# A change to a kernel

A Trainium2 kernel in raw Bass. Each change is traced through the code before it is run; then its result is given, and at the end why.

## The inputs

From the reference program:

~~~python
kernel_name = 'mk_sandwich_d1_jaxref_r8_e17496'
_drawn_inputs = setup_inputs
def setup_inputs(seed: int=0):
    np.random.seed(seed)
    _w = jnp.asarray
    def _L0_attn_setup():
        import math
        import jax, jax.numpy as jnp
        import numpy as np
        N_HEADS = 16
        D_EMBED = 128
        key = jax.random.key(seed)
        ks = jax.random.split(key, 5)
        b, l, d = (2, 256, D_EMBED)
        return {'x': jax.random.normal(ks[0], (b, l, d), dtype=jnp.float32), 'w_in': jax.random.normal(ks[1], (3 * d, d), dtype=jnp.float32) * 0.02, 'b_in': jax.random.normal(ks[2], (3 * d,), dtype=jnp.float32) * 0.02, 'w_out': jax.random.normal(ks[3], (d, d), dtype=jnp.float32) * 0.02, 'b_out': jax.random.normal(ks[4], (d,), dtype=jnp.float32) * 0.02}
    _L0_attn_in = _L0_attn_setup()
    def _L0_ffn_setup():
        import jax, jax.numpy as jnp
        import numpy as np
        E = 8
        K = 2
        D = 128
        H = 342
        B, S = (2, 256)
        def _moe_forward(x, centroid, Wg, bg, W1, b1, W2, b2):
            T = x.shape[0] * x.shape[1]
            xs = x.reshape(T, D)
            d2 = jnp.sum(xs * xs, axis=-1, keepdims=True) + jnp.sum(centroid * centroid, axis=-1)[None, :] - 2.0 * (xs @ centroid.T)
            dist = jnp.sqrt(jnp.maximum(d2, 1e-12))
            w, sel = jax.lax.top_k(dist, K)
            w = jax.nn.softmax(w.astype(jnp.float32), axis=1).astype(x.dtype)
            we = jnp.zeros((T, E), dtype=x.dtype).at[jnp.arange(T)[:, None], sel].add(w)
            out = jnp.zeros_like(xs)
            for e in range(E):
                h = jax.nn.silu(xs @ Wg[e] + bg[e]) * (xs @ W1[e] + b1[e])
                out = out + we[:, e:e + 1] * (h @ W2[e] + b2[e])
            return out.reshape(x.shape)
        key = jax.random.key(seed)
        ks = jax.random.split(key, 9)
        scale = 0.02
        return {'x': jax.random.normal(ks[0], (B, S, D), dtype=jnp.float32), 'centroid': jax.random.normal(ks[1], (E, D), dtype=jnp.float32), 'Wg': jax.random.normal(ks[2], (E, D, H), dtype=jnp.float32) * scale, 'bg': jnp.zeros((E, H), dtype=jnp.float32), 'W1': jax.random.normal(ks[3], (E, D, H), dtype=jnp.float32) * scale, 'b1': jnp.zeros((E, H), dtype=jnp.float32), 'W2': jax.random.normal(ks[4], (E, H, D), dtype=jnp.float32) * scale, 'b2': jnp.zeros((E, D), dtype=jnp.float32)}
    _L0_ffn_in = _L0_ffn_setup()
    _d = {'L0_attn_x': _L0_attn_in['x'], 'L0_attn_w_in': _L0_attn_in['w_in'], 'L0_attn_b_in': _L0_attn_in['b_in'], 'L0_attn_w_out': _L0_attn_in['w_out'], 'L0_attn_b_out': _L0_attn_in['b_out'], 'L0_ffn_centroid': _L0_ffn_in['centroid'], 'L0_ffn_Wg': _L0_ffn_in['Wg'], 'L0_ffn_bg': _L0_ffn_in['bg'], 'L0_ffn_W1': _L0_ffn_in['W1'], 'L0_ffn_b1': _L0_ffn_in['b1'], 'L0_ffn_W2': _L0_ffn_in['W2'], 'L0_ffn_b2': _L0_ffn_in['b2']}
    _x0 = _d['L0_attn_x']
    _d['L0_attn_x'] = jax.random.normal(jax.random.fold_in(jax.random.key(seed), 1), (8, 256, 128), dtype=_x0.dtype)
    del _x0
    return _d
def setup_inputs(seed=0):
    import zlib
    import numpy as np
    out = dict(_drawn_inputs(seed))
    spreads = {'L0_ffn_bg': (0.0, 0.293), 'L0_ffn_b1': (0.0, 0.282), 'L0_ffn_b2': (0.0, 0.1)}
    factors = {}
    for name, (base, spread) in spreads.items():
        noise = np.random.default_rng([zlib.crc32(name.encode()), seed]).standard_normal(out[name].shape)
        drawn = base * np.exp(spread * noise) if base else spread * noise
        out[name] = jnp.asarray(drawn.astype(out[name].dtype))
    for name, factor in factors.items():
        out[name] = (out[name] * factor).astype(out[name].dtype)
    return out
~~~

## The kernel

This version passes the check below. Parts that the changes do not touch are left out, as marked.

~~~python
import concourse.bass as bass
from concourse import mybir
from contextlib import ExitStack
def need(eng, sem, value):
    if isinstance(value, int) and value <= 0:
        return
    eng.wait_ge(sem, value)
def sandwich_layer(nc, x, w_qk, b_qk, w_v, b_v, w_o, b_o, cent, wg, bg, w1, b1, w2, b2, parts, head_rows,
                   ident_in, iota_in, out):
    fp32, fp32r, u32 = mybir.dt.float32, mybir.dt.float32r, mybir.dt.uint32
    ALU, ACT, AX = mybir.AluOpType, mybir.ActivationFunctionType, mybir.AxisListType
    NB, L, D = x.shape
    T = L // 128
    E, _, H = wg.shape
    HC = 3
    HP = H // HC
# ... lines 17 to 23 stand in the diff
    LAST = NB - 1
    ctx = ExitStack()
    with ctx:
        def sb(name, shape, dt=fp32):
            return ctx.enter_context(nc.sbuf_tensor(name, shape, dt))
        def sem(name):
            return ctx.enter_context(nc.semaphore(name))
        ident = sb("ident", [128, 128])
        iota = sb("iota", [128, T, E])
        part_sel = sb("part_sel", [128, 4])
        head_sel = sb("head_sel", [128, 4])
        wqk_sb = sb("wqk_sb", [128, QK, 128])
        bqk_raw = sb("bqk_raw", [128, QK])
# ... lines 37 to 45 left out
        w_raw = [sb(f"w_raw{i}", [128, E, H]) for i in range(2)]
        w_hi = [sb(f"w_hi{i}", [128, E, H], fp32r) for i in range(2)]
        w_lo = [sb(f"w_lo{i}", [128, E, H], fp32r) for i in range(2)]
        bg_sb = sb("bg_sb", [HP, E, HC])
        b1_sb = sb("b1_sb", [HP, E, HC])
        w2_sb = sb("w2_sb", [HP + 1, E, HC, D])
        half_pow = sb("half_pow", [128, T, E])
# ... lines 53 to 55 left out
        xnT = sb("xnT", [128, L])
        y_qk = sb("y_qk", [128, QK, L])
        y_sign = sb("y_sign", [128, QK, L], fp32r)
# ... lines 59 to 65 stand in the diff
        opt = sb("opt", [128, T, D])
        optT = sb("optT", [128, L])
        attn = sb("attn", [128, T, D])
        attn_n = sb("attn_n", [128, T, D])
        x1 = sb("x1", [128, 2, T, D])
# ... lines 71 to 78 left out
        dist_sq = sb("dist_sq", [128, T, E])
        dist = sb("dist", [128, T, E])
# ... lines 81 to 90 left out
        silu = sb("silu", [HP, 2, HC, L])
# ... lines 92 to 94 left out
        acc_n = sb("acc_n", [128, T, D])
        spare = sb("spare", [128, 1])
        out_sb = sb("out_sb", [128, 2, T, D])
        stats = {k: sb(f"stats_{k}", [128, T, 6]) for k in ("in", "attn", "mid", "moe")}
        mean_var = {k: sb(f"mean_var_{k}", [128, T, 2]) for k in ("in", "attn", "mid", "moe")}
        var_eps = {k: sb(f"var_eps_{k}", [128, T]) for k in ("in", "attn", "mid", "moe")}
        rstd = {k: sb(f"rstd_{k}", [128, T]) for k in ("in", "attn", "mid", "moe")}
        psum = ctx.enter_context(nc.psum_tensor("psum", [128, 8, 512], fp32))
# ... lines 103 to 118 stand in the diff
        cent_ps_ready = sem("cent_ps_ready")
        cent_norm_done = sem("cent_norm_done")
        w_hi_done = sem("w_hi_done")
        w_lo_done = sem("w_lo_done")
# ... lines 123 to 126 left out
        xnT_ready = sem("xnT_ready")
        qk_ps = sem("qk_ps")
        qk_read = sem("qk_read")
        sign_ready = sem("sign_ready")
        part_ready = sem("part_ready")
        q_head_ready = sem("q_head_ready")
        v_ps = sem("v_ps")
        v_ready = sem("v_ready")
        scores_ready = sem("scores_ready")
        max_ready = sem("max_ready")
        exp_done = sem("exp_done")
# ... lines 138 to 149 left out
        x2T_ready = sem("x2T_ready")
# ... lines 151 to 153 left out
        dot_read = sem("dot_read")
        dist_step = sem("dist_step")
        dist_sq_ready = sem("dist_sq_ready")
        dist_ready = sem("dist_ready")
# ... lines 158 to 161 left out
        we_step = sem("we_step")
        we_ready = sem("we_ready")
        gu_ps = sem("gu_ps")
        silu_done = sem("silu_done")
        h_ready = sem("h_ready")
        y_ps = sem("y_ps")
        y_w_ready = sem("y_w_ready")
# ... lines 169 to 175 stand in the diff
            stage(1, 1)
            with eng.Fori(1, NB // 2 - 1) as r:
                stage(2 * r, 0)
                stage(2 * r + 1, 1)
            for s in range(NB - 2, NB + 2):
                stage(s, s % 2)
        def kind(s):
            if not isinstance(s, int):
                return True, True, True
            return s < NB, 1 <= s <= NB, s >= 2
# ... lines 186 to 207 stand in the diff
                need(sp, x1_ready, b - 1)
                sp.dma_start(x_sb[:, par, :, :],
                             x[bass.ds(b, 1), :, :].rearrange("b (t p) d -> p (b t) d", p=128)).then_inc(x_in[par], 16)
# ... lines 211 to 228 stand in the diff
                for t in range(T):
                    last = nc.tensor.transpose(bank[:, t * 128:(t + 1) * 128], rows[:, t, :], ident[:, :])
                last.then_inc(done, 1)
            def project_transpose(b):
                need(pe, xn_ready, b + 1)
                transpose_rows(misc[0], xn, xnT_ps)
            def project_qk(b, i):
                pe.wait_ge(qk_read, 8 * b + 2 * (i - 1)) if i >= 2 else None
                for n in range(2):
                    last = nc.tensor.matmul(misc[(i + 1) % 2][:, n * L:(n + 1) * L], wqk_sb[:, 2 * i + n, :],
                                            xnT[:, :], start=True, stop=True)
                last.then_inc(qk_ps, 1)
            def project_v(b):
                pe.wait_ge(qk_read, 8 * b + 8)
                for t in range(T):
# ... lines 244 to 262 stand in the diff
                if e == 0:
                    pe.wait_ge(h_ready, E * b + E)
                if e % 2 == 0 and e >= 4:
                    pe.wait_ge(y_w_ready, (E // 2) * b + e // 2 - 1)
                for t in range(T):
                    for c in range(HC):
                        k = HP + (c == 0)
                        last = nc.tensor.matmul(y_bank(e // 2)[:, ((e % 2) * T + t) * D:((e % 2) * T + t + 1) * D],
                                                h_sb[0:k, e, c, t * 128:(t + 1) * 128], w2_sb[0:k, e, c, :],
                                                start=(c == 0), stop=(c == HC - 1))
# ... lines 273 to 283 stand in the diff
                for c in range(HC):
# ... lines 285 to 291 stand in the diff
                last.then_inc(gu_ps, 1)
# ... lines 293 to 333 stand in the diff
                            pe.wait_ge(qk_read, 8 * (s + 1) + 6)
                        else:
                            pe.wait_ge(dot_read, s)
                        pe.wait_ge(opt_ready, s + 1)
                        transpose_rows(misc[1], opt, optT_ps)
                    if e == 3 and has_proj:
                        project_v(s + 1)
                    if e == 4 and has_scores:
                        pe.wait_ge(optT_ready, s + 1)
                        for t in range(T):
# ... lines 344 to 360 stand in the diff
            def evacuate_xnT(b):
                act.wait_ge(xnT_ps, b + 1)
                need(act, v_ps, b)
                nc.scalar.activation(xnT[:, :], misc[0][:, 0:L], ACT.Copy).then_inc(xnT_ready, 1)
            def evacuate_qk(b, i):
                act.wait_ge(qk_ps, 4 * b + i + 1)
                if i == 0:
                    need(act, part_ready, 2 * b)
                for n in range(2):
# ... lines 370 to 383 stand in the diff
                if e >= 2:
                    act.wait_ge(h_ready, E * b + e - 1)
# ... lines 386 to 430 stand in the diff
            def ln_stats(k, src, b):
                step, n = ln_step[k], 5
# ... lines 433 to 439 left out
                nc.vector.tensor_scalar(var_eps[k][:, :], mean_var[k][:, :, 1], EPS, None, ALU.add).then_inc(step, 1)
            def ln_scale(k, dst, src, b, done):
                dve.wait_ge(ln_rstd[k], b + 1)
                for t in range(T):
                    last = nc.vector.tensor_scalar(dst[:, t, :], src[:, t, :], mean_var[k][:, t, 0:1],
                                                   rstd[k][:, t:t + 1], ALU.subtract, ALU.mult)
                last.then_inc(done, 1)
            def norm_input_stats(b, par):
                dve.wait_ge(x_in[par], 16 * ((b - par) // 2 + 1) if isinstance(b, int) else (b - par) * 8 + 16)
                ln_stats("in", x_sb[:, par, :, :], b)
            def norm_input(b, par):
# ... lines 451 to 464 stand in the diff
            def take_v(b):
                dve.wait_ge(v_ps, b + 1)
# ... lines 467 to 478 stand in the diff
                dve.wait_ge(att_w_done, b + 1)
                dve.wait_ge(v_ready, b + 1)
                need(dve, optT_ps, b)
                nc.vector.tensor_tensor(opt[:, :, :].rearrange("p t (h d) -> p (t h) d", d=HD),
                                        v_sb[:, :, :].rearrange("p t (h d) -> p (t h) d", d=HD),
                                        att_w[:, :].unsqueeze(2).to_broadcast([128, T * NH, HD]),
                                        ALU.mult).then_inc(opt_ready, 1)
            def take_attn(b):
                dve.wait_ge(attn_ps, b + 1)
                nc.vector.tensor_tensor(attn[:, :, :], misc[1][:, 0:T * D].rearrange("p (t d) -> p t d", t=T),
                                        bo_sb[:, :].unsqueeze(1).to_broadcast([128, T, D]), ALU.add).then_inc(attn_ready, 1)
                dve.wait_ge(attn_ready, b + 1)
                ln_stats("attn", attn, b)
# ... lines 492 to 497 stand in the diff
            def norm_mid(b, par):
                need(dve, x2T_ps, b)
                ln_scale("mid", x2, x1[:, par, :, :], b, x2_ready)
                dve.wait_ge(x2_ready, b + 1)
                need(dve, dist_step, 2 * b)
                for t in range(T):
                    last = nc.vector.scalar_tensor_tensor(x2_junk[:, t, :], x2[:, t, :], 1.0, x2[:, t, :],
                                                          ALU.mult, ALU.mult, accum_out=x2_norm[:, t:t + 1])
                last.then_inc(x2_norm_done, 1)
            def split_x2(b):
                dve.wait_ge(x2T_ready, b + 1)
# ... lines 509 to 513 left out
            def square_distance(b):
                dve.wait_ge(dot_ps, b + 1)
                dve.wait_ge(x2_norm_done, b + 1)
                nc.vector.scalar_tensor_tensor(dot_d[:, :, :], misc[1][:, 0:T * E].rearrange("p (t e) -> p t e", t=T),
                                               -2.0, cent_norm[:, :, :], ALU.mult, ALU.add).then_inc(dot_read, 1)
# ... lines 519 to 523 left out
            def route(b, par):
                dve.wait_ge(dist_ready, b + 1)
                nc.vector.memset(spare[:, :], 0.0)
                for t in range(T):
                    nc.vector.max(top[:, t, :], dist[:, t, :]).then_inc(route_step, 1)
                dve.wait_ge(route_step, 6 * b + 2)
                nc.vector.tensor_tensor(delta[:, par, :], top[:, :, 1], top[:, :, 0], ALU.subtract).then_inc(delta_ready, 1)
                for t in range(T):
                    nc.vector.max_index(top_idx[:, t, :], top[:, t, :], dist[:, t, :]).then_inc(route_step, 1)
                dve.wait_ge(route_step, 6 * b + 4)
                nc.vector.tensor_copy(top_idf[:, :, :], top_idx[:, :, 0:2]).then_inc(route_step, 1)
                dve.wait_ge(route_step, 6 * b + 5)
                for k in range(2):
                    last = nc.vector.tensor_tensor(pick[:, par, k, :, :], iota[:, :, :],
                                                   top_idf[:, :, k:k + 1].to_broadcast([128, T, E]), ALU.is_equal)
                last.then_inc(route_step, 1)
            def expert_weights(b, par):
                dve.wait_ge(e_delta_ready, b + 1)
                nc.vector.tensor_scalar(den[:, :], e_delta[:, :], 1.0, None, ALU.add).then_inc(we_step, 1)
                dve.wait_ge(we_step, 4 * b + 1)
                nc.vector.reciprocal(w_top[:, 0, :], den[:, :]).then_inc(we_step, 1)
                dve.wait_ge(we_step, 4 * b + 2)
                nc.vector.tensor_tensor(w_top[:, 1, :], e_delta[:, :], w_top[:, 0, :], ALU.mult).then_inc(we_step, 1)
                dve.wait_ge(we_step, 4 * b + 3)
                dve.wait_ge(route_step, 6 * b + 6)
                for k in range(2):
                    last = nc.vector.tensor_tensor(w_pick[:, k, :, :], pick[:, par, k, :, :],
                                                   w_top[:, k, :].unsqueeze(2).to_broadcast([128, T, E]), ALU.mult)
                last.then_inc(we_step, 1)
# ... lines 553 to 571 stand in the diff
                                        .to_broadcast([128, 2 * T, D]),
                                        ALU.mult).then_inc(y_w_ready, 1)
# ... lines 574 to 648 stand in the diff
            def ln_root(k, b):
                pool.wait_ge(ln_step[k], 5 * b + 5)
                nc.gpsimd.tensor_tensor(rstd[k][:, :], var_eps[k][:, :], rsqrt_pow[:, :], ALU.pow).then_inc(ln_rstd[k], 1)
# ... lines 652 to 667 stand in the diff
                        pool.wait_ge(acc_step, (E - 1) * b + 2 * pair - 1 + a)
                        nc.gpsimd.tensor_tensor(acc[:, :], acc[:, :], ya[a], ALU.add).then_inc(acc_step, 1)
            def stage(s, par):
# ... lines 671 to 692 stand in the diff
            nc.gpsimd.memset(h_sb[:, :, 0, :], 1.0).then_inc(fills, 1)
# ... lines 694 to 699 stand in the diff
def kernel(L0_attn_x, L0_attn_w_in, L0_attn_b_in, L0_attn_w_out, L0_attn_b_out, L0_ffn_centroid, L0_ffn_Wg, L0_ffn_bg,
           L0_ffn_W1, L0_ffn_b1, L0_ffn_W2, L0_ffn_b2):
# ... lines 702 to 716 left out
    iota = np.tile(np.arange(experts, dtype=np.float32), (128, 2, 1))
# ... lines 718 to 737 left out
~~~

## The check

Each version is built for the chip and then run in the instruction-level simulator with its race detector on. The run must end, and the outputs must be finite and agree with the reference within bounds. A version can fail by a data race, a semaphore race, a deadlock, NaN or inf, wrong values, a read of memory that it has not written, or a refusal by the build. The simulator fills memory that was never written with NaN and refuses most reads of bytes that still belong to an earlier tile. The race detector takes semaphore waits and drains, with what follows from them, as order. Queue order serves between TensorE's matmuls and transposes, except in the row-tile case below; on another engine it does not order a compute instruction's write after an earlier compute instruction's read, whatever the distance. It also counts as data races, when nothing orders them, two engines on one PSUM bank and 32-partition quadrant, reads included; two matmuls from different row tiles of one tiling mode into one bank and quadrant; and two Pool instructions in which different Q7 cores both read or both write the same 16 partitions, the cores being counted from each operand's start partition. A wait on an engine's compute instruction covers its earlier compute instructions. Most reads of SBUF or PSUM bytes last written under another tensor's name are refused, padding included.

## Change 1, to the kernel above

~~~diff
--- before.py
+++ after.py
@@ -17,7 +17,7 @@
     NH = 16
     HD = D // NH
     G = 4
-    SG = T * G
+    NU = NH * T // 2
     QK = 2 * G
     SCALE = float(HD) ** -0.5
     EPS = 1e-5
@@ -59,7 +59,7 @@
         qk_part = sb("qk_part", [128, QK, L], fp32r)
         q_head = sb("q_head", [128, G, 4, L], fp32r)
         v_sb = sb("v_sb", [128, T, D])
-        neg_max = sb("neg_max", [128, SG, 4])
+        neg_max = sb("neg_max", [128, NU, 2])
         row_sum = sb("row_sum", [128, T * NH])
         rec_sum = sb("rec_sum", [128, T * NH])
         att_w = sb("att_w", [128, T * NH])
@@ -103,16 +103,20 @@
         misc = [psum[:, 6, :], psum[:, 7, :]]
         def gu_bank(e):
             return psum[:, 3 * (e % 2):3 * (e % 2) + 3, :].rearrange("p a b -> p (a b)")
-        def score_bank(g):
-            return psum[:, 2 * (g % 2):2 * (g % 2) + 2, :].rearrange("p a b -> p (a b)")
+        UP_AT = (4, 5, 3)
+        def score_bank(u):
+            return psum[:, (0, 1, 3, 4)[u % 4], :]
         def y_bank(pair):
-            return psum[:, 4 + pair % 2, :]
+            return psum[:, 2 + 3 * (pair % 2), :]
         consts_in = sem("consts_in")
+        ident_in_sem = sem("ident_in_sem")
+        qk_w_in = sem("qk_w_in")
         proj_w_in = sem("proj_w_in")
-        moe_w_in = sem("moe_w_in")
+        w_raw_in = [sem("w_gate_in"), sem("w_up_in")]
+        moe_b_in = sem("moe_b_in")
         moe_w2_in = sem("moe_w2_in")
         x_in = [sem("x_in0"), sem("x_in1")]
-        out_sent = [sem("out_sent0"), sem("out_sent1")]
+        out_sent = sem("out_sent")
         fills = sem("fills")
         bqk_scaled = sem("bqk_scaled")
         cent_sq_done = sem("cent_sq_done")
@@ -169,7 +173,7 @@
         acc_step = sem("acc_step")
         acc_n_ready = sem("acc_n_ready")
         out_ready = sem("out_ready")
-        N_CONST, N_PROJ, N_MOE, N_W2 = 4 * 16, 7 * 16, 4 * 16, 2 * 16
+        N_CONST, N_QK, N_PROJ, N_MOE, N_W2 = 3 * 16, 2 * 16, 5 * 16, 2 * 16, 2 * 16
         block = ctx.enter_context(nc.Block())
         def stages(eng, stage):
             stage(0, 0)
@@ -186,22 +190,22 @@
         @block.sync
         def _(sp):
             sp.dma_start(x_sb[:, 0, :, :], x[0].rearrange("(t p) d -> p t d", p=128)).then_inc(x_in[0], 16)
-            sp.dma_start(ident[:, :], ident_in).then_inc(consts_in, 16)
+            sp.dma_start(ident[:, :], ident_in).then_inc(ident_in_sem, 16)
+            sp.dma_start(wqk_sb[:, :, :], w_qk).then_inc(qk_w_in, 16)
+            sp.dma_start(bqk_raw[:, :], b_qk).then_inc(qk_w_in, 16)
             sp.dma_start(part_sel[:, :], parts).then_inc(consts_in, 16)
             sp.dma_start(head_sel[:, :], head_rows).then_inc(consts_in, 16)
-            sp.dma_start(wqk_sb[:, :, :], w_qk).then_inc(proj_w_in, 16)
-            sp.dma_start(bqk_raw[:, :], b_qk).then_inc(proj_w_in, 16)
+            sp.dma_start(iota[:, :, :], iota_in).then_inc(consts_in, 16)
             sp.dma_start(wv_sb[:, :], w_v).then_inc(proj_w_in, 16)
             sp.dma_start(bv_sb[:, :], b_v).then_inc(proj_w_in, 16)
             sp.dma_start(x_sb[:, 1, :, :], x[1].rearrange("(t p) d -> p t d", p=128)).then_inc(x_in[1], 16)
             sp.dma_start(wo_sb[:, :], w_o).then_inc(proj_w_in, 16)
             sp.dma_start(bo_sb[:, :], b_o).then_inc(proj_w_in, 16)
             sp.dma_start(cent_sb[:, :], cent).then_inc(proj_w_in, 16)
-            sp.dma_start(iota[:, :, :], iota_in).then_inc(consts_in, 16)
-            sp.dma_start(w_raw[0][:, :, :], wg.rearrange("e d h -> d e h")).then_inc(moe_w_in, 16)
-            sp.dma_start(w_raw[1][:, :, :], w1.rearrange("e d h -> d e h")).then_inc(moe_w_in, 16)
-            sp.dma_start(bg_sb[:, :, :], bg).then_inc(moe_w_in, 16)
-            sp.dma_start(b1_sb[:, :, :], b1).then_inc(moe_w_in, 16)
+            sp.dma_start(w_raw[0][:, :, :], wg.rearrange("e d h -> d e h")).then_inc(w_raw_in[0], 16)
+            sp.dma_start(w_raw[1][:, :, :], w1.rearrange("e d h -> d e h")).then_inc(w_raw_in[1], 16)
+            sp.dma_start(bg_sb[:, :, :], bg).then_inc(moe_b_in, 16)
+            sp.dma_start(b1_sb[:, :, :], b1).then_inc(moe_b_in, 16)
             sp.dma_start(w2_sb[0:HP, :, :, :], w2.rearrange("e (c p) d -> p e c d", p=HP)).then_inc(moe_w2_in, 16)
             sp.dma_start(w2_sb[HP:HP + 1, :, 0, :], b2.rearrange("(a e) d -> a e d", a=1)).then_inc(moe_w2_in, 16)
             def load(b, par):
@@ -211,18 +215,18 @@
             def store(b, par):
                 need(sp, out_ready, b + 1)
                 sp.dma_start(out[bass.ds(b, 1), :, :].rearrange("b (t p) d -> p (b t) d", p=128),
-                             out_sb[:, par, :, :]).then_inc(out_sent[par], 16)
+                             out_sb[:, par, :, :]).then_inc(out_sent, 16)
             load(2, 0)
             with sp.Fori(1, NB // 2 - 1) as r:
                 load(2 * r + 1, 1)
                 store(2 * r - 2, 0)
+                sp.wait_ge(out_sent, 16 * (2 * r - 1))
                 load(2 * r + 2, 0)
                 store(2 * r - 1, 1)
             load(LAST, 1)
             for b in range(NB - 4, NB):
                 store(b, b % 2)
-            sp.wait_ge(out_sent[0], 16 * NB // 2)
-            sp.wait_ge(out_sent[1], 16 * NB // 2)
+            sp.wait_ge(out_sent, 16 * NB)
         @block.tensor
         def _(pe):
             def transpose_rows(bank, rows, done):
@@ -244,19 +248,19 @@
                     last = nc.tensor.matmul(misc[0][:, t * D:(t + 1) * D], xnT[:, t * 128:(t + 1) * 128],
                                             wv_sb[:, :], start=True, stop=True)
                 last.then_inc(v_ps, 1)
-            def scores(s, gi):
-                t, g = gi // G, gi % G
-                if gi == 0:
+            def scores(s, u):
+                t, g, half = u // (2 * G), u // 2 % G, u % 2
+                if u == 0:
                     pe.wait_ge(part_ready, 2 * s + 2)
-                if t == 0:
+                if t == 0 and half == 0:
                     pe.wait_ge(q_head_ready, G * s + g + 1)
-                if gi < 2:
-                    need(pe, h_ready, E * (s - 2) + E - 1 + gi)
+                if u < 4:
+                    need(pe, h_ready, E * (s - 2) + E - 1 + u // 2)
                 else:
-                    pe.wait_ge(exp_done, SG * s + gi - 1)
-                for j in range(4):
-                    last = nc.tensor.matmul(score_bank(gi)[:, j * L:(j + 1) * L],
-                                            q_head[:, g, j, t * 128:(t + 1) * 128], qk_part[:, G + g, :],
+                    pe.wait_ge(exp_done, NU * s + u - 3)
+                for n in range(2):
+                    last = nc.tensor.matmul(score_bank(u)[:, n * L:(n + 1) * L],
+                                            q_head[:, g, 2 * half + n, t * 128:(t + 1) * 128], qk_part[:, G + g, :],
                                             start=True, stop=True)
                 last.then_inc(scores_ready, 1)
             def second_product(b, e):
@@ -273,11 +277,12 @@
                 if e % 2:
                     last.then_inc(y_ps, 1)
             def gate_up(b, e):
+                if e < 2:
+                    pe.wait_ge(exp_done, NU * (LAST + 1) if isinstance(b, int) and b == LAST
+                               else NU * (b + 2) - 2 + 2 * e)
+                    need(pe, y_w_ready, (E // 2) * b - 1 + e)
                 if e == 0:
                     pe.wait_ge(x2_lo_ready, b + 1)
-                    pe.wait_ge(exp_done, SG * NB if isinstance(b, int) and b == LAST else SG * (b + 2))
-                elif e == 1:
-                    need(pe, y_w_ready, (E // 2) * b)
                 if e >= 2:
                     pe.wait_ge(h_ready, E * b + e - 1)
                 bank = gu_bank(e)
@@ -285,7 +290,8 @@
                     for m in range(2):
                         hi = w_hi[m][:, e, c * HP:(c + 1) * HP]
                         lo = w_lo[m][:, e, c * HP:(c + 1) * HP]
-                        dst = bank[0:HP, (m * HC + c) * L:(m * HC + c + 1) * L]
+                        at = UP_AT[c] if m else c
+                        dst = bank[0:HP, at * L:(at + 1) * L]
                         nc.tensor.matmul(dst, hi, x2_hi[:, :], start=True, stop=False)
                         nc.tensor.matmul(dst, hi, x2_lo[:, :], start=False, stop=False)
                         last = nc.tensor.matmul(dst, lo, x2_hi[:, :], start=False, stop=True)
@@ -293,41 +299,43 @@
             def stage(s, par):
                 has_scores, has_gu, has_y = kind(s)
                 has_proj = not isinstance(s, int) or s < LAST
-                for gi in range(SG):
+                for e in range(-2, E):
                     if has_scores:
-                        scores(s, gi)
-                    if has_y:
-                        second_product(s - 2, gi)
-                    if has_gu and gi == 1:
+                        for u in (2 * e + 4, 2 * e + 5):
+                            if u < NU:
+                                scores(s, u)
+                    if has_y and e >= 0:
+                        second_product(s - 2, e)
+                    if has_gu and e == 1:
                         pe.wait_ge(x2_ready, s)
                         if has_scores:
                             pe.wait_ge(v_ready, s + 1)
                         transpose_rows(misc[0], x2, x2T_ps)
-                    if has_gu and gi == 3:
+                    if has_gu and e == 4:
                         pe.wait_ge(x2T_ready, s)
                         for t in range(T):
                             last = nc.tensor.matmul(misc[1][:, t * E:(t + 1) * E], x2T[:, t * 128:(t + 1) * 128],
                                                     cent_sb[:, :], start=True, stop=True)
                         last.then_inc(dot_ps, 1)
+                    if has_proj and e == 5:
+                        need(pe, x2T_ready, s)
+                        if isinstance(s, int) and s == 0:
+                            pe.wait_ge(v_ready, 1)
+                        project_transpose(s + 1)
+                if has_proj:
+                    need(pe, dot_read, s)
+                    pe.wait_ge(xnT_ready, s + 2)
+                    project_qk(s + 1, 0)
+                    project_qk(s + 1, 1)
                 if isinstance(s, int) and s == 1:
-                    pe.wait_ge(w_lo_done, 2)
+                    pe.wait_ge(w_lo_done, 2 * E)
                     pe.wait_ge(moe_w2_in, N_W2)
-                if has_proj:
-                    need(pe, x2T_ready, s)
-                    if isinstance(s, int) and s == 0:
-                        pe.wait_ge(v_ready, 1)
-                    project_transpose(s + 1)
                 for e in range(E):
                     if has_gu:
                         gate_up(s - 1, e)
                     if e == 0 and has_proj:
-                        pe.wait_ge(xnT_ready, s + 2)
-                        need(pe, dot_read, s)
-                        project_qk(s + 1, 0)
-                        project_qk(s + 1, 1)
+                        project_qk(s + 1, 2)
                     if e == 1 and has_proj:
-                        project_qk(s + 1, 2)
-                    if e == 2 and has_proj:
                         project_qk(s + 1, 3)
                     if e == 2 and has_scores:
                         if has_proj:
@@ -344,17 +352,17 @@
                             last = nc.tensor.matmul(misc[1][:, t * D:(t + 1) * D], optT[:, t * 128:(t + 1) * 128],
                                                     wo_sb[:, :], start=True, stop=True)
                         last.then_inc(attn_ps, 1)
-            pe.wait_ge(consts_in, N_CONST)
+            pe.wait_ge(ident_in_sem, 16)
+            project_transpose(0)
+            pe.wait_ge(xnT_ready, 1)
+            pe.wait_ge(qk_w_in, N_QK)
+            for i in range(QK // 2):
+                project_qk(0, i)
             pe.wait_ge(proj_w_in, N_PROJ)
-            project_transpose(0)
+            project_v(0)
             pe.wait_ge(cent_sq_done, 1)
             pe.wait_ge(fills, 4)
             nc.tensor.matmul(misc[1][:, 0:E], ones[:, :], cent_sq[:, :], start=True, stop=True).then_inc(cent_ps_ready, 1)
-            pe.wait_ge(xnT_ready, 1)
-            pe.wait_ge(cent_norm_done, 2)
-            for i in range(QK // 2):
-                project_qk(0, i)
-            project_v(0)
             stages(pe, stage)
         @block.scalar
         def _(act):
@@ -370,14 +378,14 @@
                     g = 2 * i + n
                     nc.scalar.activation(y_qk[:, g, :], misc[(i + 1) % 2][:, n * L:(n + 1) * L], ACT.Identity,
                                          bias=bqk_sb[:, g:g + 1], scale=SCALE if g < G else 1.0).then_inc(qk_read, 1)
-            def exps(s, gi):
-                act.wait_ge(max_ready, SG * s + gi + 1)
-                if gi == 0:
+            def exps(s, u):
+                act.wait_ge(max_ready, NU * s + u + 1)
+                if u == 0:
                     need(act, att_w_done, s)
-                for j in range(4):
-                    tile = score_bank(gi)[:, j * L:(j + 1) * L]
-                    last = nc.scalar.activation(tile, tile, ACT.Exp, bias=neg_max[:, gi, j:j + 1],
-                                                accum_out=row_sum[:, gi * 4 + j:gi * 4 + j + 1])
+                for n in range(2):
+                    tile = score_bank(u)[:, n * L:(n + 1) * L]
+                    last = nc.scalar.activation(tile, tile, ACT.Exp, bias=neg_max[:, u, n:n + 1],
+                                                accum_out=row_sum[:, 2 * u + n:2 * u + n + 1])
                 last.then_inc(exp_done, 1)
             def gate_silu(b, e):
                 act.wait_ge(gu_ps, E * b + e + 1)
@@ -386,45 +394,47 @@
                 else:
                     need(act, h_ready, E * b + e - 1)
                 for c in range(HC):
-                    last = nc.scalar.activation(silu[:, e % 2, c, :], gu_bank(e)[0:HP, c * L:(c + 1) * L], ACT.Silu,
-                                                bias=bg_sb[:, e, c:c + 1])
-                last.then_inc(silu_done, 1)
+                    nc.scalar.activation(silu[:, e % 2, c, :], gu_bank(e)[0:HP, c * L:(c + 1) * L], ACT.Silu,
+                                                bias=bg_sb[:, e, c:c + 1]).then_inc(silu_done, 1)
             def stage(s, par):
                 has_scores, has_gu, has_y = kind(s)
                 has_proj = not isinstance(s, int) or s < LAST
                 if has_y:
                     act.wait_ge(delta_ready, s - 1)
-                    need(act, we_step, 4 * (s - 2))
                     nc.scalar.activation(e_delta[:, :], delta[:, par, :], ACT.Exp).then_inc(e_delta_ready, 1)
-                for gi in range(SG):
+                for u in range(NU):
                     if has_scores:
-                        exps(s, gi)
-                    if has_gu and gi == 2:
+                        exps(s, u)
+                    if has_gu and u == 7:
                         act.wait_ge(x2T_ps, s)
                         need(act, dot_ps, s - 1)
                         need(act, x2_lo_ready, s - 1)
                         nc.scalar.activation(x2T[:, :], misc[0][:, 0:L], ACT.Copy).then_inc(x2T_ready, 1)
+                    if has_proj and u == 14:
+                        evacuate_xnT(s + 1)
+                if isinstance(s, int) and s == 1:
+                    act.wait_ge(moe_b_in, N_MOE)
+                nc.scalar.preload_act_table(ACT.Silu)
                 if has_proj:
-                    evacuate_xnT(s + 1)
+                    evacuate_qk(s + 1, 0)
+                    evacuate_qk(s + 1, 1)
                 for e in range(E):
                     if has_gu:
                         gate_silu(s - 1, e)
                     if e == 0 and has_proj:
-                        evacuate_qk(s + 1, 0)
-                        evacuate_qk(s + 1, 1)
+                        evacuate_qk(s + 1, 2)
                     if e == 1 and has_proj:
-                        evacuate_qk(s + 1, 2)
-                    if e == 2 and has_proj:
                         evacuate_qk(s + 1, 3)
                     if e == 3 and has_scores:
                         act.wait_ge(optT_ps, s + 1)
                         need(act, attn_ps, s)
                         nc.scalar.activation(optT[:, :], misc[1][:, 0:L], ACT.Copy).then_inc(optT_ready, 1)
+                if not isinstance(s, int) or s <= NB:
+                    nc.scalar.preload_act_table(ACT.Exp)
             evacuate_xnT(0)
             act.wait_ge(bqk_scaled, 2)
             for i in range(QK // 2):
                 evacuate_qk(0, i)
-            act.wait_ge(moe_w_in, N_MOE)
             stages(act, stage)
         @block.vector
         def _(dve):
@@ -451,14 +461,11 @@
                 need(dve, xnT_ps, b)
                 ln_scale("in", xn, x_sb[:, par, :, :], b, xn_ready)
             def split_qk(b, side):
-                dve.wait_ge(qk_read, 8 * b + 4 * (side + 1))
                 grp = slice(G * side, G * side + G)
                 if side:
-                    need(dve, scores_ready, SG * b)
+                    need(dve, scores_ready, NU * b)
                 else:
                     need(dve, q_head_ready, G * b)
-                nc.vector.tensor_scalar(y_sign[:, grp, :], y_qk[:, grp, :], part_sel[:, 2 * side + 1:2 * side + 2],
-                                        None, ALU.mult).then_inc(sign_ready, 1)
                 dve.wait_ge(sign_ready, 2 * b + side + 1)
                 nc.vector.scalar_tensor_tensor(qk_part[:, grp, :], y_qk[:, grp, :], part_sel[:, 2 * side:2 * side + 1],
                                                y_sign[:, grp, :].bitcast(fp32), ALU.mult, ALU.add).then_inc(part_ready, 1)
@@ -467,12 +474,12 @@
                 need(dve, opt_ready, b)
                 nc.vector.tensor_tensor(v_sb[:, :, :], misc[0][:, 0:T * D].rearrange("p (t d) -> p t d", t=T),
                                         bv_sb[:, :].unsqueeze(1).to_broadcast([128, T, D]), ALU.add).then_inc(v_ready, 1)
-            def row_max(s, gi):
-                dve.wait_ge(scores_ready, SG * s + gi + 1)
-                nc.vector.tensor_reduce(neg_max[:, gi, :], score_bank(gi).rearrange("p (j m) -> p j m", j=4),
+            def row_max(s, u):
+                dve.wait_ge(scores_ready, NU * s + u + 1)
+                nc.vector.tensor_reduce(neg_max[:, u, :], score_bank(u).rearrange("p (n m) -> p n m", n=2),
                                         AX.X, ALU.max, negate=True).then_inc(max_ready, 1)
             def weight_values(b):
-                dve.wait_ge(exp_done, SG * (b + 1))
+                dve.wait_ge(exp_done, NU * (b + 1))
                 nc.vector.reciprocal(rec_sum[:, :], row_sum[:, :]).then_inc(rec_done, 1)
                 dve.wait_ge(rec_done, b + 1)
                 nc.vector.tensor_tensor(att_w[:, :], row_sum[:, :], rec_sum[:, :], ALU.mult).then_inc(att_w_done, 1)
@@ -492,6 +499,7 @@
             def add_attn(b, par):
                 ln_scale("attn", attn_n, attn, b, attn_n_ready)
                 dve.wait_ge(attn_n_ready, b + 1)
+                need(dve, out_ready, b - 1)
                 nc.vector.tensor_tensor(x1[:, par, :, :], x_sb[:, par, :, :], attn_n[:, :, :], ALU.add).then_inc(x1_ready, 1)
                 dve.wait_ge(x1_ready, b + 1)
                 ln_stats("mid", x1[:, par, :, :], b)
@@ -553,19 +561,20 @@
                 dve.wait_ge(we_step, 4 * b + 4)
                 nc.vector.tensor_tensor(we[:, :, :].rearrange("p e t -> p t e"), w_pick[:, 0, :, :], w_pick[:, 1, :, :], ALU.add).then_inc(we_ready, 1)
             def hidden(b, e):
-                dve.wait_ge(silu_done, E * b + e + 1)
                 if e == 0:
                     need(dve, y_ps, (E // 2) * b)
                 for c in range(HC):
+                    dve.wait_ge(silu_done, (E * b + e) * HC + c + 1)
                     last = nc.vector.scalar_tensor_tensor(h_sb[0:HP, e, c, :],
-                                                          gu_bank(e)[0:HP, (HC + c) * L:(HC + c + 1) * L],
+                                                          gu_bank(e)[0:HP, UP_AT[c] * L:(UP_AT[c] + 1) * L],
                                                           b1_sb[:, e, c:c + 1], silu[:, e % 2, c, :], ALU.add, ALU.mult)
                 last.then_inc(h_ready, 1)
             def weight_outputs(b, pair):
                 dve.wait_ge(y_ps, (E // 2) * b + pair + 1)
                 if pair == 0:
                     dve.wait_ge(we_ready, b + 1)
-                need(dve, acc_step, (E - 1) * b + max(2 * pair - 3, 0))
+                if pair >= 2:
+                    dve.wait_ge(acc_step, (E - 1) * b + 2 * pair - 3)
                 nc.vector.tensor_tensor(y_w[:, pair % 2, :, :, :].rearrange("p a t d -> p (a t) d"),
                                         y_bank(pair).rearrange("p (a d) -> p a d", d=D),
                                         we[:, 2 * pair:2 * pair + 2, :].rearrange("p a t -> p (a t)").unsqueeze(2)
@@ -574,75 +583,75 @@
             def finish_stats(b):
                 dve.wait_ge(acc_step, (E - 1) * (b + 1))
                 ln_stats("moe", acc[:, :].rearrange("p (t d) -> p t d", t=T), b)
-            def finish(b, par):
-                need(dve, out_sent[par], (b - par) * 8)
+            def finish_scale(b, par):
+                need(dve, out_ready, b)
                 ln_scale("moe", acc_n, acc[:, :].rearrange("p (t d) -> p t d", t=T), b, acc_n_ready)
-                dve.wait_ge(acc_n_ready, b + 1)
-                nc.vector.tensor_tensor(out_sb[:, par, :, :], x1[:, par, :, :], acc_n[:, :, :], ALU.add)\
-                    .then_inc(out_ready, 1)
             def stage(s, par):
                 has_scores, has_gu, has_y = kind(s)
                 has_proj = not isinstance(s, int) or s < LAST
-                for gi in range(SG):
+                for u in range(NU):
                     if has_scores:
-                        row_max(s, gi)
-                    if has_y and gi == 0:
+                        row_max(s, u)
+                    if isinstance(s, int) and s == 0:
+                        split_weights(u % 2, u // 2)
+                    if has_gu and u == 2:
+                        norm_mid(s - 1, 1 - par)
+                    if has_y and u == 3:
                         expert_weights(s - 2, par)
-                    if has_y and gi % 2 and gi >= 1:
-                        weight_outputs(s - 2, gi // 2)
-                    if has_gu and gi == 2:
+                    if has_proj and u == 4:
+                        norm_input_stats(s + 1, 1 - par)
+                    if has_y and u in (6, 10, 14, 15):
+                        weight_outputs(s - 2, (6, 10, 14, 15).index(u))
+                    if has_proj and u == 8:
+                        norm_input(s + 1, 1 - par)
+                    if has_gu and u == 11:
                         split_x2(s - 1)
-                    if has_gu and gi == 4:
+                    if has_gu and u == 15:
                         square_distance(s - 1)
-                    if has_proj and gi == 5:
-                        norm_input_stats(s + 1, 1 - par)
-                    if has_proj and gi == 6:
-                        norm_input(s + 1, 1 - par)
                 if has_scores:
                     weight_values(s)
-                if isinstance(s, int) and s == 0:
-                    split_weights()
+                if isinstance(s, int) and s == 1:
+                    dve.wait_ge(moe_b_in, N_MOE)
                 for e in range(E):
                     if has_gu:
                         hidden(s - 1, e)
                     if e == 0 and has_y:
                         finish_stats(s - 2)
                     if e == 1 and has_y:
-                        finish(s - 2, par)
-                    if e == 1 and has_proj:
+                        finish_scale(s - 2, par)
+                    if e == 2 and has_proj:
                         split_qk(s + 1, 0)
-                    if e == 2 and has_gu:
-                        route(s - 1, 1 - par)
                     if e == 3 and has_proj:
                         split_qk(s + 1, 1)
                     if e == 4 and has_proj:
                         take_v(s + 1)
                     if e == 5 and has_scores:
                         take_attn(s)
+                    if e == 6 and has_gu:
+                        route(s - 1, 1 - par)
                     if e == 6 and has_scores:
                         add_attn(s, par)
-                    if e == 7 and has_scores:
-                        norm_mid(s, par)
-            def split_weights():
-                dve.wait_ge(moe_w_in, N_MOE)
-                for m in range(2):
-                    nc.vector.tensor_copy(w_hi[m][:, :, :], w_raw[m][:, :, :]).then_inc(w_hi_done, 1)
-                    dve.wait_ge(w_hi_done, m + 1)
-                    nc.vector.tensor_tensor(w_lo[m][:, :, :], w_raw[m][:, :, :], w_hi[m][:, :, :].bitcast(fp32),
-                                            ALU.subtract).then_inc(w_lo_done, 1)
+            def split_weights(m, e):
+                if e == 0:
+                    dve.wait_ge(w_raw_in[m], 16)
+                nc.vector.tensor_copy(w_hi[m][:, e, :], w_raw[m][:, e, :]).then_inc(w_hi_done, 1)
+                dve.wait_ge(w_hi_done, 2 * e + m + 1)
+                nc.vector.tensor_tensor(w_lo[m][:, e, :], w_raw[m][:, e, :], w_hi[m][:, e, :].bitcast(fp32),
+                                        ALU.subtract).then_inc(w_lo_done, 1)
             norm_input_stats(0, 0)
             norm_input(0, 0)
-            dve.wait_ge(proj_w_in, N_PROJ)
-            dve.wait_ge(consts_in, N_CONST)
+            dve.wait_ge(qk_w_in, N_QK)
             nc.vector.tensor_scalar(bqk_sb[:, 0:G], bqk_raw[:, 0:G], SCALE, None, ALU.mult).then_inc(bqk_scaled, 1)
             nc.vector.tensor_copy(bqk_sb[:, G:QK], bqk_raw[:, G:QK]).then_inc(bqk_scaled, 1)
+            dve.wait_ge(proj_w_in, N_PROJ)
             nc.vector.tensor_tensor(cent_sq[:, :], cent_sb[:, :], cent_sb[:, :], ALU.mult).then_inc(cent_sq_done, 1)
+            dve.wait_ge(consts_in, N_CONST)
+            split_qk(0, 0)
+            split_qk(0, 1)
+            take_v(0)
             dve.wait_ge(cent_ps_ready, 1)
             for t in range(T):
                 nc.vector.tensor_copy(cent_norm[:, t, :], misc[1][:, 0:E]).then_inc(cent_norm_done, 1)
-            split_qk(0, 0)
-            split_qk(0, 1)
-            take_v(0)
             stages(dve, stage)
         @block.gpsimd
         def _(pool):
@@ -652,16 +661,28 @@
             def mask_heads(b, g):
                 pool.wait_ge(part_ready, 2 * b + 1)
                 if g == 0:
-                    need(pool, scores_ready, SG * b)
+                    need(pool, scores_ready, NU * b)
                 nc.gpsimd.tensor_tensor(q_head[:, g, :, :],
                                         qk_part[:, g, :].bitcast(fp32).unsqueeze(1).to_broadcast([128, 4, L]),
                                         head_sel[:, :].unsqueeze(2).to_broadcast([128, 4, L]),
                                         ALU.mult).then_inc(q_head_ready, 1)
+            def sign_qk(b, side):
+                pool.wait_ge(qk_read, 8 * b + 4 * (side + 1))
+                need(pool, part_ready, 2 * b)
+                grp = slice(G * side, G * side + G)
+                nc.gpsimd.tensor_tensor(y_sign[:, grp, :], y_qk[:, grp, :],
+                                        part_sel[:, 2 * side + 1:2 * side + 2].unsqueeze(2)
+                                        .to_broadcast([128, G, L]), ALU.mult).then_inc(sign_ready, 1)
+            def add_moe(b, par):
+                pool.wait_ge(acc_n_ready, b + 1)
+                if isinstance(b, int):
+                    need(pool, out_sent, 16 * b)
+                nc.gpsimd.tensor_tensor(out_sb[:, par, :, :], x1[:, par, :, :], acc_n[:, :, :], ALU.add)\
+                    .then_inc(out_ready, 1)
             def accumulate(b, pair):
                 pool.wait_ge(y_w_ready, (E // 2) * b + pair + 1)
                 ya = [y_w[:, pair % 2, a, :, :].rearrange("p t d -> p (t d)") for a in range(2)]
                 if pair == 0:
-                    need(pool, acc_n_ready, b)
                     nc.gpsimd.tensor_tensor(acc[:, :], ya[0], ya[1], ALU.add).then_inc(acc_step, 1)
                 else:
                     for a in range(2):
@@ -671,22 +692,32 @@
                 has_scores, has_gu, has_y = kind(s)
                 has_proj = not isinstance(s, int) or s < LAST
                 for pair in range(E // 2):
+                    if has_proj and pair == 0:
+                        ln_root("in", s + 1)
                     if has_y:
                         accumulate(s - 2, pair)
-                    if pair == 2 and has_gu:
-                        pool.wait_ge(dist_step, 2 * s)
-                        nc.gpsimd.tensor_tensor(dist[:, :, :], dist_sq[:, :, :], half_pow[:, :, :], ALU.pow)\
-                            .then_inc(dist_ready, 1)
-                    if pair == 2 and has_proj:
-                        ln_root("in", s + 1)
                 if has_y:
                     ln_root("moe", s - 2)
                 if has_proj:
-                    for g in range(G):
-                        mask_heads(s + 1, g)
+                    sign_qk(s + 1, 0)
+                if has_y:
+                    add_moe(s - 2, par)
+                if has_proj:
+                    sign_qk(s + 1, 1)
+                    mask_heads(s + 1, 0)
+                if has_gu:
+                    pool.wait_ge(dist_step, 2 * s)
+                    nc.gpsimd.tensor_tensor(dist[:, :, :], dist_sq[:, :, :], half_pow[:, :, :], ALU.pow)\
+                        .then_inc(dist_ready, 1)
                 if has_scores:
                     ln_root("attn", s)
+                if has_proj:
+                    mask_heads(s + 1, 1)
+                if has_scores:
                     ln_root("mid", s)
+                if has_proj:
+                    mask_heads(s + 1, 2)
+                    mask_heads(s + 1, 3)
             nc.gpsimd.memset(rsqrt_pow[:, :], -0.5).then_inc(fills, 1)
             nc.gpsimd.memset(half_pow[:, :, :], 0.5).then_inc(fills, 1)
             nc.gpsimd.memset(ones[:, :], 1.0).then_inc(fills, 1)
@@ -694,6 +725,8 @@
             pool.wait_ge(fills, 2)
             ln_root("in", 0)
             pool.wait_ge(consts_in, N_CONST)
+            sign_qk(0, 0)
+            sign_qk(0, 1)
             for g in range(G):
                 mask_heads(0, g)
             stages(pool, stage)
~~~

### Trace

**Step 1. Hunks in order.**
- `SG` gives way to `NU = NH*T//2` = 16 score units. `neg_max` becomes [128,16,2].
- Score units take banks 0,1,3,4. y pairs take banks 2,5. `UP_AT` moves the up slots to 4,5,3.
- Input semaphores are split up and `out_sent` becomes one semaphore.
- SP: DMA order, one added wait in the loop, and the final wait.
- PE: `scores`, `gate_up`, the stage order and the prologue. The `cent_norm_done` wait goes.
- ACT: per-unit exps, per-chunk `silu_done`, table preloads. The `we_step` wait before `e_delta` goes.
- DVE: `y_sign` and the last add leave. `norm_mid` moves to the next stage, `route` to e=6, and `split_weights` goes per expert.
- Pool: gains `sign_qk` and `add_moe`. The `acc_n_ready` wait in `accumulate` goes.

**Step 2. Input counts.** consts has three DMAs (parts, head_rows, iota) = 48. qk_w has 2, proj has 5 (w_v, b_v, w_o, b_o, cent), moe_b has 2, and each w_raw semaphore has 1. All match the constants. Uses: PE waits `ident_in_sem` before the transpose. ACT's bias follows `bqk_scaled`. DVE and Pool wait `consts_in` before `part_sel`. ACT and DVE wait `moe_b_in` at s=1, the first gate/up stage.

**Step 3. Can one `out_sent` be met by the wrong stores?** The Trainium skill's DMA page warns that DMAs sharing a semaphore can fill each other's counts, so each value must equal everything issued. `Fori(1,3)` runs r=1,2. At r=1, store 0 is out and the wait is 16. At r=2, stores 0,1,2 are out and the wait is 48. Pool's `16*b` for b=4 is 64; store 4 needs `out_ready` 5, which `add_moe(4)` itself produces, so only stores 0–3 exist. The end waits for 128. Each wait demands every issued store in full.

**Step 4. Does `add_moe` overwrite `out_sb` under a store in the loop, where it has no wait?** b=2 runs in stage 4 and reuses store 0's buffer. `load(4,0)` follows the wait for 16; DVE's `norm_input_stats(4)` in stage 3 waits for that load, and Pool's `ln_root("in",4)` waits for DVE. For b=3, stage 5, store 1: `load(6,0)` follows the wait for 48, and `ln_root("in",6)` comes at pair 0 of stage 5, ahead of `add_moe(3)`. The order arrives through the load. No cycle: the 48 needs `add_moe(2)` of stage 4.

**Step 5. Score banks.** Unit u≥4 waits `exp_done` 16s+u-3, so u=4 waits for unit 0, same bank. At s≥2, units 0,1 (banks 0,1) need `h_ready` 8(s-2)+7, which is expert 6; units 2,3 need expert 7. At s=1 both values are ≤0 and skipped, leaving units 12–15 of stage 0. `part_ready` 4 comes from `split_qk(1,1)`, after `weight_values(0)` waited `exp_done` 16, so the banks are free.

**Step 6. gate_up against scores and y.** For b=s-1, e=0 waits `exp_done` 16(s+1)-2: units to 13, the last on banks 0,1. It also waits `y_w_ready` 4(s-1)-1, which is pair 2, the last on bank 2. e=1 waits for all 16 units and pair 3 (bank 5). At b=7 the value is 128. For pairs 0 and 1, `h_ready` 8b+8 frees banks 2 and 5.

**Step 7. Do ACT and DVE meet in one bank now that silu is per chunk?** Slots per three banks: gate0,gate1 | gate2,up2 | up0,up1. DVE c=0 and c=1 read the third bank while ACT reads the first or second. DVE c=2 reads the second bank only after `silu_done` (8b+e)*3+3, when ACT has finished there. Each accumulation group ends before the next `start=True` in its bank, which clears bits, not data. Clean.

**Step 8. Indices.** `row_sum` 2u+n = 16t+4g+2·half+n, the old order. The loop from e=-2 issues pairs (0,1) through (14,15) at e=5, then nothing. `split_weights` runs 2e+m+1 = u+1, ending at 16, PE's `w_lo_done` wait.

**Step 9. Removed waits.**
- `cent_norm_done`: the next bank-7 write is `project_qk(1,0)`, after `xnT_ready` 2, hence `xnT_ps` 2, hence `xn_ready` 2, issued by DVE after the cent copies.
- `we_step` before `e_delta`: `delta_ready` s-1 comes from DVE's `route(s-2)`, after `expert_weights(s-3)`.
- `acc_n_ready` in `accumulate`: Pool's `add_moe(b-1)` already waited for it.
- `acc_step` for pairs 0 and 1: `finish_stats(b-1)` waited for 7b.
- `qk_read` in `split_qk`: `sign_ready` carries it.

**Step 10. Shared SBUF.** x1[par] is rewritten by `add_attn(s)` after `out_ready` s-1, that is after `add_moe(s-2)`; this also covers DVE's older read in `norm_mid(s-2)` through `acc_n_ready`. acc_n is rewritten after `out_ready` b. y_sign waits `part_ready` 2b. Pool writing `y_sign` as fp32r has the same kind of output as `q_head`; its operands are SBUF, starting at partition 0. `parts` is not printed, so only the same product is claimed.

**Step 11. misc banks.** Bank 6: x2 transpose after `v_ready` s+1; xn transpose after `x2T_ready` s; qk after `xnT_ready`. Bank 7: dot after x2, whose DVE producer follows `take_attn`; qk 0 after `dot_read` s; opt after `qk_read` 8(s+1)+6. Nothing overlaps.

**Step 12. Is there a cycle in a middle stage?** PE e=1 needs x2 from DVE u=2, available after units 0–2. ACT at u=7 needs that transpose, issued after unit 7 in the same step e=1. DVE u=6 needs y pair 0, finished at PE e=1. DVE u=8 needs Pool's "in" root, which stands first in Pool's stage. PE e=5 needs xn from u=8. ACT u=14 needs PE e=5. DVE u=15 needs y pair 3 from PE e=7, whose bank wait is for pair 1 (u=10). Second half: Pool's "moe" root needs DVE e=0; `sign_qk(.,0)` needs ACT's first two evacuations; DVE e=2 waits for it. `sign_qk(.,1)` follows `add_moe`, fed at DVE e=1, and ACT's e=1 evacuation; DVE e=3 waits. `route` at e=6 needs dist, which follows `mask_heads(.,0)`, fed at e=2. The attn root comes after e=5. No cycle. Stages 8 and 9 drop the score and projection terms with their waits.

**Step 13. Weighing.** No fault was found. `preload_act_table` is a new builder call whose effect the Trainium skill does not say; it touches no tensor. The riskiest access is Pool's unguarded `out_sb` write in the loop, closed by `sp.wait_ge(out_sent, 16 * (2 * r - 1))` ahead of `load(2 * r + 2, 0)`. The forecast is a pass.

Verdict before the run: it passes the check (chance of passing: 86 in 100).

### Result

The version passed the check.

## Why change 1 passed

A near version failed with a data race:

~~~text
PsumBankConflict: PSUM bank conflict (core 0): DVE READ(psum) and the earlier Activation READ(psum) both use PSUM bank 1, partitions 0-31, and nothing orders them: the earlier instruction is Activation instruction #92 and engine DVE is only synchronized with Activation instructions through #90.
Prior Instruction I-2212 : ACT Activation out=[dt.float32@silu_set+512:[[1536, 114], [1, 256]]] in=[dt.float32@psum_set+512:[[4096, 114], [1, 256]], dt.float32@bg_sb_set+2:[[24, 114], [1, 1]], 1, 0] func=ActivationFunctionType.Silu  update:S[silu_done]++1
[cut]
~~~

From that version to this one (the hunks that bear on the fault; 4 others are left out):

~~~diff
--- before.py
+++ after.py
@@ -104,4 +104,5 @@
         def gu_bank(e):
             return psum[:, 3 * (e % 2):3 * (e % 2) + 3, :].rearrange("p a b -> p (a b)")
+        UP_AT = (4, 5, 3)
         def score_bank(u):
             return psum[:, (0, 1, 3, 4)[u % 4], :]
@@ -289,5 +291,6 @@
                         hi = w_hi[m][:, e, c * HP:(c + 1) * HP]
                         lo = w_lo[m][:, e, c * HP:(c + 1) * HP]
-                        dst = bank[0:HP, (m * HC + c) * L:(m * HC + c + 1) * L]
+                        at = UP_AT[c] if m else c
+                        dst = bank[0:HP, at * L:(at + 1) * L]
                         nc.tensor.matmul(dst, hi, x2_hi[:, :], start=True, stop=False)
                         nc.tensor.matmul(dst, hi, x2_lo[:, :], start=False, stop=False)
@@ -564,5 +567,5 @@
                     dve.wait_ge(silu_done, (E * b + e) * HC + c + 1)
                     last = nc.vector.scalar_tensor_tensor(h_sb[0:HP, e, c, :],
-                                                          gu_bank(e)[0:HP, (HC + c) * L:(HC + c + 1) * L],
+                                                          gu_bank(e)[0:HP, UP_AT[c] * L:(UP_AT[c] + 1) * L],
                                                           b1_sb[:, e, c:c + 1], silu[:, e % 2, c, :], ALU.add, ALU.mult)
                 last.then_inc(h_ready, 1)
~~~

`hidden` now waits per chunk: `dve.wait_ge(silu_done, (E * b + e) * HC + c + 1)`. DVE may therefore run chunk 0 while ACT still reads gate chunks 1 and 2. `UP_AT = (4, 5, 3)`, used in both `gate_up` and `hidden`, keeps the two readers apart. The 256-column slots fill three 512-column banks as gate 0, 1 | gate 2, up 2 | up 0, up 1. DVE chunks 0 and 1 read only the third bank. Chunk 2 reads the second bank, after the third `silu_done` increment of that expert.

The near version has the same per-chunk wait but puts up chunk c at slot `HC + c`. Up 0 is then slot 3, in the second bank beside gate 2 (slot 2). The message's Activation #92 reads `psum_set+512`, slot 2, and writes `silu_set+512`, chunk 2. DVE is synchronized only through #90, which is chunk 0 by that count. The DVE instruction is not printed in full; likely it is chunk 0 on slot 3.

The rule: two engines must not touch one PSUM bank and quadrant unordered, reads included. The check, the message and the Trainium skill's PSUM page all state it; the page records a chip error for ScalarE and VectorE reads too.

The trace in hindsight. Step 7 decided it: it asked whether ACT and DVE meet in one bank once silu is per chunk, and closed it with the slots and the third `silu_done` increment. The recounted values hold: `out_sent` waits of 16, 48, 64 and 128, `exp_done` 16(s+1)-2, and `w_lo_done` 16. Step 13 named the `out_sb` write as the riskiest access, while the near version's run broke at step 7's place. Step 10 left the contents of `parts` open, and step 13 left the effect of `preload_act_table` open; the pass shows only that neither breaks the check in the simulator.

To carry over. When one wait per expert is split into a wait per chunk, list for each chunk which PSUM bank each engine may still be reading, because the finer wait no longer covers the later chunks that share a bank.
